# A change to a kernel

A Trainium2 kernel in raw Bass. Each change is traced through the code before it is run; then its result is given, and at the end why.

## The inputs

From the reference program:

~~~python
kernel_name = 'mk_cond_seq_d2_seqx_r4_d7c5d6'
~~~

The reference program's inputs, by name, type and shape:

~~~text
x: float32 [64, 64, 512]
itok_B_17_1546: int32 [64]
itok_B_1_2: int32 [64]
_lenS: int32 [64]
L0_cond_Wq: float32 [512, 512]
L0_cond_Wk: float32 [512, 512]
L0_cond_Wv: float32 [512, 512]
L0_cond_Wp: float32 [512, 512]
L0_cond_bp: float32 [512]
L0_cond_cW1: float32 [512, 2048]
L0_cond_cb1: float32 [2048]
L0_cond_cW2: float32 [2048, 512]
L0_cond_cb2: float32 [512]
L0_cond_mW1: float32 [1024, 2048]
L0_cond_mb1: float32 [2048]
L0_cond_mW2: float32 [2048, 512]
L0_cond_mb2: float32 [512]
L1_cond_W_down: float32 [3, 512, 256]
L1_cond_b_down: float32 [3, 256]
L1_cond_W_up: float32 [3, 256, 512]
L1_cond_b_up: float32 [3, 512]
L1_cond_gamma: float32 [3, 512]
L1_cond_beta: float32 [3, 512]
~~~

## The kernel

This version passes the check below. Parts that the changes do not touch are left out, as marked.

~~~python
from contextlib import ExitStack
import concourse.bass as bass
from concourse import mybir
P = 128
F32 = mybir.dt.float32
F32R = mybir.dt.float32r
I32 = mybir.dt.int32
ALU = mybir.AluOpType
ACT = mybir.ActivationFunctionType
AX_X = mybir.AxisListType.X
B, S, D = 64, 64, 512
H = 4 * D
R, KD = 3, 256
TOK = 512
NT = B * S // TOK
BT = TOK // S
DC = D // P
JH = H // P
NP = TOK // P
SCALE = float(D) ** -0.5
# ... lines 21 to 24 left out
P1, P5, P7, P6, P2, P4, P3 = range(7)
FORM = (0, 2, 4, 5, 1, 3, 6)
BANK = (0, 3, 2, 1, 0, 2, 3)
RHS = ({P1: (0, 1), P2: (2, 3), P3: (6, 7), P5: (8, 9), P7: (10, 11), P6: (12, 13), P4: (4, 5)},
       {P1: (0, 2), P2: (1, 3), P3: (4, 8), P5: (5, 9), P7: (6, 10), P6: (7, 11), P4: (12, 13)})
# ... lines 30 to 48 left out
PRE_X = (1, 1, 2, 1, 1, 1, 1, 0)
PRE_W = (1, 1, 1, 1, 1, 1, 1, 0)
def pre_block(Q, place):
    s, r = divmod(Q, 2 * NQ)
    q = r - NQ
    pre = PRE_X if s + 1 < NS else PRE_W
    if q < 0 or place < 3 - pre[q]:
        return None
    return 2 * DC * s + sum(pre[:q]) + place - (3 - pre[q])
LATE = B - 2 * BT
NG = 2 * R
NPAIR = B // 2 + R // 2
NSLOT = 2 * NPAIR
SLOTS_KNOWN = 8 + (2 * NG + 3) + NG + 11
UNROLL = 4
CB1, MB1, BP, CB2, MB2 = 0, JH, 2 * JH, 2 * JH + DC, 2 * JH + 2 * DC
NBIAS = 2 * JH + 3 * DC
def program(nc, xT, xk, w1c, w1m, w2c, w2m, wqT, wkT, wvT, wp, bias, target, role,
            wd, wu, bd, bu, gamma, beta, out):
# ... lines 68 to 73 stand in the diff
    ctx = ExitStack()
    with ctx:
        def sb(name, shape, dt=F32, on=ctx):
            return on.enter_context(nc.sbuf_tensor(name, shape, dt))
        def sem(name):
            return ctx.enter_context(nc.semaphore(name))
        def f32(ap):
            return ap.bitcast(F32)
        def hl(name, shape, on=ctx):
            return sb(name + "_hi", shape, F32R, on), sb(name + "_lo", shape, F32R, on)
        bias_sb = sb("bias_sb", [P, NBIAS])
        ident = sb("ident", [P, P])
        iota_p = sb("iota_p", [P, DC])
        iota_f = sb("iota_f", [P, NSLOT])
        ohb = sb("ohb", [P, DC, B])
        first_t = sb("first_t", [1, NPAIR], I32)
        second_t = sb("second_t", [1, NPAIR], I32)
        role_t = sb("role_t", [1, NPAIR], I32)
        bucol = sb("bucol", [P, R, DC])
        mhalf = sb("mhalf", [P, 1])
# ... lines 94 to 99 stand in the diff
        rinv = sb("rinv", [P, 1])
        pe_ = sb("p_exp", [P, P])
        pn = sb("p_norm", [P, P])
        tgt_i = sb("tgt_i", [P, B], I32)
        tgt_f = sb("tgt_f", [P, B])
        with ExitStack() as l1_rows:
            gam = sb("gam", [P, R, D], on=l1_rows)
            bet = sb("bet", [P, R, D], on=l1_rows)
            yo = sb("yo", [P, UNROLL, D], on=l1_rows)
            yg = sb("yg", [P, 2, D], on=l1_rows)
        w1_hi, w1_lo = hl("w1", [P, RING, D])
        wr = sb("w1_blocks", [P, 7, D])
        wd_st = wr[:, 0:6, :].rearrange("p (r h) n -> p r (h n)", h=2)
        w2_st = sb("w2_st", [P, 2, D])
        with ExitStack() as at_pre:
            pt_hl = sb("pt_hi_lo", [P, 2, P], F32R, at_pre)
            s_sb = sb("s_sb", [P, S], on=at_pre)
        pre_x = sb("pre_x", [P, TOK])
        pre_hi = sb("pre_hi", [P, TOK], F32R)
        with ExitStack() as sorting:
            role_i = sb("role_i", [B, 1], I32, sorting)
# ... lines 121 to 124 left out
            before = sb("before", [B, B], on=sorting)
# ... lines 126 to 137 left out
            slots = sb("slots", [1, 3, NPAIR, 2], on=sorting)
            empty = sb("empty", [1, NPAIR, 2], on=sorting)
            fill = sb("fill", [1, 3, NPAIR], on=sorting)
            pick = sb("pick", [1, 3, NPAIR], on=sorting)
# ... lines 142 to 158 left out
        f1 = sb("f1", [P, DC, TOK])
# ... lines 160 to 164 left out
        with ExitStack() as at_af:
            zr = sb("z_rest", [P, DC, TOK], on=at_af)
            zc = sb("z_cms", [P, DC, TOK], on=at_af)
            with ExitStack() as at_l1:
                wd_hi, wd_lo = hl("wd", [P, R, DC, KD], at_l1)
                zs = sb("zs", [P, 4, 2, DC, S], on=at_l1)
# ... lines 171 to 232 left out
        pt_mm, pt_hi_s, pt_lo_s = sem("pt_mm"), sem("pt_hi_ready"), sem("pt_lo_ready")
        o_mm, o_part, o_sum, o_hi, o_lo = sem("output_mm"), sem("output_part"), sem("output_summed"), sem("output_hi"), sem("output_lo")
        x2_in, zr_in, zc_in, zc2_in = sem("x_t2_for_sum"), sem("x_t1_for_z"), sem("c_t1_for_z"), sem("c_t2_for_z")
        rest_s, z1_s, z1_ready, z2_s, z2_ready = sem("z1_rest"), sem("z1_unclipped"), sem("z1_ready"), sem("z2_unclipped"), sem("z2_ready")
        z1_stored, z2_stored, last_stored = sem("z1_stored"), sem("z2_stored"), [sem("last_z1_stored"), sem("last_z2_stored")]
        const_in, const_s, pool_c = sem("constants_loaded"), sem("dve_constants"), sem("pool_constants")
        ohb_s, zero_p = sem("onehot_bias"), sem("p_exp_zeroed")
        qk_loaded = [sem(f"wq_wk_loaded{k}") for k in range(DC)]
        wv_loaded, wp_loaded = sem("wv_loaded"), sem("wp_loaded")
        qw_hi, qw_lo = sem("projection_hi"), sem("projection_lo")
        wa_mm, wa_out, wa_stored = sem("product_mm"), sem("product_out"), [sem("qk_stored"), sem("vp_stored")]
        sort_in, sort_v, sort_mm, sorted_s = sem("roles_loaded"), sem("sort_vector"), sem("sort_mm"), sem("order_ready")
        wd_loaded, wd_hi_s, wd_lo_s = sem("down_loaded"), sem("down_hi"), sem("down_lo")
        wu_in = sem("up_halves_in")
        brow_zero, row_in, bu_loaded = sem("bias_rows_zeroed"), sem("bias_rows_in"), sem("up_bias_loaded")
        gb_loaded, ones_s, mhalf_s = sem("gamma_beta_loaded"), sem("ones_ready"), sem("minus_half")
        zl = [sem(f"z_loaded{k}") for k in range(4)]
        zh_s, zl_s, zf_s = sem("z_hi_split"), sem("z_lo_split"), sem("z_plus_bias")
# ... lines 251 to 257 stand in the diff
            return bias_sb[:, col:col + 1]
        def slot_free(w):
            s, r = divmod(w - RING, QW)
            if r < DC:
                return proj_mm, 4 * DC * s + DC + r + 1
            if r < 2 * DC:
                return proj_mm, 4 * DC * (s + 1)
            if r < 2 * DC + NP_A:
                return plain_s, NP_A * s + (C12 if r < 2 * DC + 2 else C22) + 1
            q, k = divmod(r - 2 * DC - NP_A, 7)
            return prod[k], (2 * NQ - 1) * s + q + 1
        def width(g):
            return slice(0, D if g % 2 else D // 2)
        def raw_done(Q):
            s, r = divmod(Q, 2 * NQ)
            return 16 * (6 * NQ * s + (2 * (r + 1) if r < NQ else 2 * NQ + 4 * (r - NQ + 1)))
        block = ctx.enter_context(nc.Block())
        @block.sync
# ... lines 276 to 282 stand in the diff
            sp.dma_start(x_st2[:], xT[1]).then_inc(x_loaded, 16)
            sp.dma_start(role_i[:], role).then_inc(sort_in, 16)
            sp.dma_start(bias_sb[:], bias).then_inc(const_in, 16)
            with nc.allow_non_contiguous_dma("a table of 12 columns, once"):
                for r in range(R):
                    sp.dma_start(bucol[:, r, :], bu[0, r].rearrange("(c p) -> p c", p=P)).then_inc(bu_loaded, 16)
            sp.dma_start(tgt_i[:], target.to_broadcast([P, B])).then_inc(const_in, 16)
            sp.wait_ge(wa_out, DC)
            sp.dma_start(wa_dram[0:DC].rearrange("j p n -> p j n"), wr[:, 0:DC, :]).then_inc(wa_stored[0], 16)
            sp.wait_ge(wa_out, 2 * DC)
            sp.dma_start(wa_dram[DC:2 * DC].rearrange("j p n -> p j n"), h1_tile[:]).then_inc(wa_stored[1], 16)
            def load_wa(s, i):
                k = i % 6
                sp.dma_start(wr[:, k, :], wa_dram[i]).then_inc(wa_in[k], 16)
            def load_blocks(Q):
                q = Q % NQ
                for side in range(2):
                    rows = slice(2 * side, 2 * side + 2)
                    if Q % (2 * NQ) < NQ:
# ... lines 302 to 314 left out
            for s in range(NS):
# ... lines 316 to 327 left out
                for r in range(2 * NQ):
# ... lines 329 to 335 left out
                    elif r == 2 * NQ - 2 and s + 1 < NS:
# ... lines 337 to 339 left out
                    elif r == 2 * NQ - 2:
                        sp.dma_start(wd_st, wd.rearrange("p r k n -> p r (k n)")).then_inc(wd_loaded, 16)
                    if r == NQ - 1:
                        for i, c in enumerate(OB):
                            sp.wait_ge(c1_s, DC * s + i + 1)
                            sp.dma_start(cf_dram[2 * s, :, c, :], f1[:, c, :]).then_inc(c1_stored[c], 16)
                        for i, c in enumerate(OB):
                            sp.wait_ge(part_s, 4 * Q + i + 1)
                            sp.dma_start(cf_dram[2 * s + 1, :, c, :], f2[:, c, :]).then_inc(c2_stored[c], 16)
            def store_z(t, tile, stored):
                sp.dma_start(z_dram[t * BT:(t + 1) * BT].rearrange("b p f -> p b f"),
                            tile[:].rearrange("p c n -> p (c n)").rearrange("p (b f) -> p b f", b=BT)
                            ).then_inc(stored, 16)
            def batch_of(table, n):
                return sp.value_load(table[0:1, n:n + 1], min_val=0, max_val=B - 1)
            def load_z(n, slot):
                batches_ = [batch_of(table, n) for table in (first_t, second_t)]
                if n >= 4:
                    sp.wait_ge(zl_s, n - 3)
                    sp.wait_ge(zf_s, n - 3)
                for k, b in enumerate(batches_):
                    sp.dma_start(zs[:, slot, k, :, :].rearrange("p c s -> p (c s)"),
                                 z_dram[bass.ds(b, 1)].rearrange("o p f -> (o p) f")).then_inc(zl[slot], 16)
# ... lines 363 to 374 stand in the diff
            sp.wait_ge(pre_stored, 32 * (2 * DC * (NS - 1) + 2 * R + 1))
            load_z(0, 0)
            sp.wait_ge(brow_zero, 1)
            sp.dma_start(f32(brow[0:2]).rearrange("p r n -> p (r n)"), bd_dram).then_inc(row_in, 16)
            load_z(1, 1)
            for n in range(2, 4):
# ... lines 381 to 386 stand in the diff
                load_z(n + 4, n)
            def unit(m, u, load):
                if load:
                    load_z(m + 6, (u + 2) % 4)
                if m:
                    store_second(m - 1, u + UNROLL - 1)
            for m in range(NPAIR):
                if m == 4 * UNROLL + 1:
                    sp.wait_ge(last_stored[0], 16)
                    sp.wait_ge(last_stored[1], 16)
                unit(m, m, m + 6 < NPAIR)
                if m == 4:
                    sp.wait_ge(z1_ready, DC * NS)
                    store_z(NT - 2, h2_tile, last_stored[0])
# ... lines 401 to 409 stand in the diff
            nc.gpsimd.memset(before[:], 1.0).then_inc(pool_c, 1)
            nc.gpsimd.memset(mhalf[:], -0.5).then_inc(mhalf_s, 1)
            pool.wait_ge(pool_c, 2)
            pool.wait_ge(mhalf_s, 1)
            nc.gpsimd.affine_select(out=ident[:], in_=ident[:], compare_op=ALU.not_equal, fill=1.0,
                                    base=0, pattern=[[-1, P]], channel_multiplier=1).then_inc(pool_c, 1)
            nc.gpsimd.affine_select(out=before[:], in_=before[:], compare_op=ALU.is_gt, fill=0.0,
                                    base=0, pattern=[[1, B]], channel_multiplier=-1).then_inc(pool_c, 1)
            nc.gpsimd.iota(iota_p[:], pattern=[[P, DC]], base=0, channel_multiplier=1,
                           allow_small_or_imprecise_dtypes=True).then_inc(pool_c, 1)
            nc.gpsimd.iota(iota_f[:], pattern=[[1, NSLOT]], base=0, channel_multiplier=0,
                           allow_small_or_imprecise_dtypes=True).then_inc(pool_c, 1)
            nc.gpsimd.iota(even[:], pattern=[[2, B // 2]], base=0, channel_multiplier=0,
                           allow_small_or_imprecise_dtypes=True).then_inc(pool_c, 1)
            def load_x_halves(t):
                pool.dma_start(f32(xs[t % 2][:]), x_dram[t].rearrange("h p c n -> p h c n")).then_inc(x_in[t % 2], 16)
            def pass_block(b, src, hi, lo):
                if b:
                    pool.wait_ge(pre_stored, 32 * b)
# ... lines 429 to 452 left out
            for s in range(NS):
# ... lines 454 to 477 left out
                    load_x_halves(2 * s + 3)
                else:
                    pool.wait_ge(prod[P3], last)
                    nc.gpsimd.memset(f32(brow[:]), 0.0).then_inc(brow_zero, 1)
                pool.wait_ge(rest_s, DC * (s + 1))
                pool.dma_start(zc[:], cf_dram[2 * s + 1]).then_inc(zc2_in, 16)
                if s + 1 < NS:
                    pool.wait_ge(z1_ready, DC * (s + 1))
                    store_z(2 * s, h2_tile, z1_stored)
            def inverse_std(n, slot):
                pool.wait_ge(ve_s, n + 1)
                nc.gpsimd.tensor_tensor(rstd[:, slot:slot + 1], veps[:, slot:slot + 1], mhalf[:],
                                        ALU.pow).then_inc(rstd_s, 1)
            def store_first(n, u):
                b = pool.value_load(first_t[0:1, bass.ds(n, 1)], min_val=0, max_val=B - 1)
                dst = out[bass.ds(b, 1)].rearrange("o s d -> (o s) d")
                pool.wait_ge(yo_s, n + 1)
                pool.dma_start(dst, yo[0:S, u % UNROLL, :]).then_inc(a_stored[u % UNROLL], 16)
            inverse_std(0, 0)
# ... lines 497 to 504 stand in the diff
                    return k, pair.index(i)
        def place(k, h):
            buf, c = {P1: (f1, h), P2: (f1, h + 2), P3: (f2, h + 2), P5: (f1, h), P7: (f2, h), P6: (f2, h + 2),
                      P4: (f1, h + 2)}[k]
            return buf[:, c, :]
        def differences(i):
            return sum(table(1, n)[0] in (P5, P7, P6, P4) for n in range(i + 1))
        def hidden_src(Q, which):
            if which == C11:
                return GB[Q // NQ % 2][0][:]
            return {C21: f1[:, 1, :], C22: f1[:, 0, :], C12: pc[:, Q % 2, :]}[which]
        def hidden_dst(which):
            tile, j = {C11: (h1_hi, 0), C21: (h1_hi, 1), C12: (h2_hi, 0), C22: (h2_hi, 1)}[which]
            lo = h1_lo if tile is h1_hi else h2_lo
            return tile[:, j, :], lo[:, j, :]
        def half_f32(gi):
            if gi % (8 * NQ) < 4 or gi % (4 * NQ) == 0:
                return pc[:, 1 - gi % 2, :]
# ... lines 523 to 528 stand in the diff
                nc.scalar.copy(wk_hl[:, 0, k, :], f1[:, k, :]).then_inc(qw_hi, 1)
            act.wait_ge(wv_loaded, 16)
            act.wait_ge(wp_loaded, 16)
            act.wait_ge(qw_lo, 2 * DC)
            for k in range(DC):
                nc.scalar.copy(wv_hl[:, 0, k, :], h1_tile[:, k, :]).then_inc(qw_hi, 1)
                nc.scalar.copy(wp_hi[:, k, :], h2_tile[:, k, :]).then_inc(qw_hi, 1)
            def split_x(t):
                act.wait_ge(*((x_loaded, 16 * t) if t else (x0_loaded, 16)))
                for c in range(DC):
                    nc.scalar.copy(xs[t][:, 0, c, :], x_sts[t][:, c, :]).then_inc(x_hi_s, 1)
            def ring_hi(w, src, cols):
                if w >= RING:
                    act.wait_ge(*slot_free(w))
                nc.scalar.copy(w1_hi[:, w % RING, cols], src).then_inc(w1_hi_s, 1)
            def split_a(s, i):
                if s == 0:
                    act.wait_ge(wa_out, DC if i < DC else 2 * DC)
                    src = wr[:, i, :] if i < DC else h1_tile[:, i - DC, :]
# ... lines 548 to 555 left out
            def split_q(Q, k):
                cols = width(Q // NQ)
                if k in (0, 4, 5):
                    act.wait_ge(raw_in, raw_done(Q))
                else:
                    act.wait_ge(sums_s, 4 * (nth(Q) - 1) + {1: 2, 2: 1, 3: 3, 6: 4}[k])
                ring_hi(ring_q(Q, k), wr[:, FORM[k], cols], cols)
            def split_next(Q, k):
                s, r = divmod(Q, 2 * NQ)
                if r < 2 * NQ - 1:
                    split_q(Q + 1, k)
                elif s + 1 < NS:
                    split_a(s + 1, k)
            def split_w2(Q, j):
# ... lines 570 to 572 left out
                elif Q:
# ... lines 574 to 601 left out
            def gelu_plain(s, which):
# ... lines 603 to 608 left out
                elif s:
                    act.wait_ge(hlo_s, 4 * Q)
                gelu_of(Q, which, PLAIN[which][:])
            def form(g, i):
# ... lines 613 to 616 left out
                elif k == P3:
# ... lines 618 to 627 left out
            def quad(Q):
                q = Q % NQ
                if Q % (2 * NQ) == 1:
                    copy_p1(Q)
                    split_q(Q, P3)
                    gelu(Q, C11)
                elif q:
# ... lines 635 to 638 left out
                    split_q(Q, P3)
# ... lines 640 to 658 left out
            def softmax(m):
# ... lines 660 to 662 left out
                for k in range(2):
                    r = slice(k * S, (k + 1) * S)
# ... lines 665 to 685 left out
            def output(m):
# ... lines 687 to 692 left out
                for h in range(2):
                    act.wait_ge(o_mm, 2 * m + h + 1)
                    for c in range(2):
                        ins = nc.scalar.activation((f1, f2)[p // NP][:, 2 * h + c, cols], o_parts(o_bank(h))[:, c, 0],
                                                   ACT.Identity, bias=bcol(BP + 2 * h + c))
                    ins.then_inc(o_part, 1)
            def output_hi(m):
# ... lines 700 to 705 left out
                nc.scalar.copy(a_form[:, DC * t:DC * (t + 1), 0, cols], (f1, f2)[t][:, :, cols]).then_inc(o_hi, 1)
            def attention(s):
# ... lines 708 to 753 left out
                split_q(Q + 1, 0)
                form_a(s, 2)
                form_a(s, 3)
                split_q(Q + 1, 1)
                gelu_plain(s, C22)
                form_a(s, 4)
                form_a(s, 5)
                split_q(Q + 1, 2)
                split_q(Q + 1, 3)
                gelu_plain(s, C12)
                split_q(Q + 1, 4)
                split_q(Q + 1, 5)
                form_a(s, 6)
                form_a(s, 7)
            def stage_c(s):
                for q in range(1, NQ):
                    quad(2 * NQ * s + q)
                Q = 2 * NQ * s + NQ
                tail(Q - 1)
                for i in range(9):
                    form(2 * s + 1, i)
# ... lines 775 to 783 stand in the diff
                tail(2 * NQ * s + 2 * NQ - 1)
            def split_z(n, u):
                if n < 2:
                    act.wait_ge(bu_loaded, 16 * R)
                    act.wait_ge(sorted_s, 3)
                slot = u % 4
                act.wait_ge(zl[slot], (n - slot) * 8 + 32)
                src = zs[:, slot].rearrange("p k c s -> p c k s")
                nc.scalar.copy(z_hi[:, u % 2].rearrange("p c (k s) -> p c k s", k=2), src).then_inc(zh_s, 1)
                r = act.value_load(role_t[0:1, bass.ds(n, 1)], min_val=0, max_val=R - 1)
                for c in range(DC):
                    ins = nc.scalar.activation(zf[:, slot, c, :].rearrange("p (k s) -> p k s", k=2), src[:, c],
                                               ACT.Identity, bias=bucol[:, bass.ds(r, 1), c])
                ins.then_inc(zf_s, 1)
            split_x(0)
            for j in (1, 3):
                act.wait_ge(wa_mm, j + 1)
                nc.scalar.copy(wr[:, 0:DC, j * P:(j + 1) * P],
                               X[j][:].rearrange("p (j n) -> p j n", j=DC)).then_inc(wa_out, 1)
# ... lines 803 to 814 left out
                stage_m(s)
            act.wait_ge(prod[P3], (2 * NQ - 1) * NS)
            act.wait_ge(wd_loaded, 16)
            for j in range(R):
                nc.scalar.copy(wd_hi[:, j].rearrange("p k n -> p (k n)"), wd_st[:, j, :]).then_inc(wd_hi_s, 1)
            split_z(0, 0)
            split_z(1, 1)
            def gelu_pair(n, slot):
                act.wait_ge(d_mm, n + 1)
                nc.scalar.activation(hs[:, slot, :], d_ps[slot][:, 0:KD], ACT.Gelu).then_inc(hgelu_s, 1)
            def unit(n, u, z, d):
                act.wait_ge(ht_mm, n + 1)
                nc.scalar.copy(ht_hi[:, u % 2, :], ht_ps[u % 2][:, 0:KD]).then_inc(ht_hi_s, 1)
                if z:
                    split_z(n + 2, u + 2)
                if d:
                    gelu_pair(n + 1, (u + 1) % 2)
            gelu_pair(0, 0)
            for n in range(2):
# ... lines 834 to 844 stand in the diff
            nc.vector.memset(ones[:], 1.0).then_inc(const_s, 1)
            dve.wait_ge(pool_c, 7)
            def split_projection(n, lo, hi, src):
                dve.wait_ge(qw_hi, n + 1)
                nc.vector.tensor_tensor(lo, src, f32(hi), ALU.subtract).then_inc(qw_lo, 1)
            nc.vector.memset(ones2f[:], 1.0).then_inc(ones_s, 1)
            dve.wait_ge(ones_s, 1)
            nc.vector.tensor_copy(ones2[:], ones2f[:]).then_inc(ones_s, 1)
            for k in range(DC):
                split_projection(2 * k, t1[:, 1, k, :], t1[:, 0, k, :], f2[:, k, :])
                split_projection(2 * k + 1, wk_hl[:, 1, k, :], wk_hl[:, 0, k, :], f1[:, k, :])
            for k in range(DC):
                split_projection(2 * DC + 2 * k, wv_hl[:, 1, k, :], wv_hl[:, 0, k, :], h1_tile[:, k, :])
                split_projection(2 * DC + 2 * k + 1, wp_lo[:, k, :], wp_hi[:, k, :], h2_tile[:, k, :])
            def onehot_bias():
                dve.wait_ge(const_in, 32)
                nc.vector.tensor_copy(tgt_f[:], tgt_i[:]).then_inc(const_s, 1)
                dve.wait_ge(const_s, 2)
                for c in range(DC):
                    nc.vector.tensor_scalar(ohb[:, c, :], tgt_f[:], iota_p[:, c:c + 1], bcol(CB2 + c),
                                            ALU.is_equal, ALU.add).then_inc(ohb_s, 1)
# ... lines 866 to 870 left out
            def sort_groups():
                dve.wait_ge(sort_in, 16)
                link(nc.vector.tensor_copy(role_f[:], role_i[:]))
                link(nc.vector.tensor_scalar(role_f[:], role_f[:], 0.0, float(R - 1), ALU.max, ALU.min))
                link(nc.vector.tensor_copy(batch_f[:, 0:1], iota_p[0:B, 0:1]))
                link(nc.vector.memset(batch_f[:, 1:2], 1.0))
                link(nc.vector.tensor_copy(batch_f[:, 2:3], role_f[:]))
                link(nc.vector.tensor_scalar(group_f[:], batch_f[:, 0:1], float(LATE), float(R), ALU.is_ge, ALU.mult))
                link(nc.vector.tensor_tensor(group_f[:], group_f[:], role_f[:], ALU.add))
                link(nc.vector.tensor_scalar(onehot[:], iota_f[0:B, 0:NG], group_f[:], None, ALU.is_equal))
            def sort_halves():
                dve.wait_ge(sort_mm, 2)
                link(nc.vector.tensor_scalar(count[:, 0:R], sort_bank[0:B, NG:NG + R], -1.0, None, ALU.add))
                for r in range(NG):
                    if r == R:
                        link(nc.vector.scalar_tensor_tensor(out=spare[:], in0=half[:, 0:R], scalar=-2.0, in1=count[:, 0:R],
                                                            op0=ALU.mult, op1=ALU.add))
                        link(nc.vector.scalar_tensor_tensor(out=count[:, R:NG], in0=spare[:], scalar=1.0,
                                                            in1=sort_bank[0:B, NG + R:2 * NG], op0=ALU.add, op1=ALU.add))
                    link(nc.vector.tensor_scalar(flags[:], even[:], count[:, r:r + 1], None, ALU.is_lt))
                    link(nc.vector.reduce_sum(half[:, r:r + 1], flags[:], AX_X))
            def sort_starts():
                link(nc.vector.memset(start[:, 0:1], 0.0))
                for r in range(1, NG):
                    link(nc.vector.scalar_tensor_tensor(out=start[:, r:r + 1], in0=half[:, r - 1:r], scalar=2.0,
                                                        in1=start[:, r - 1:r], op0=ALU.mult, op1=ALU.add))
            def sort_slots():
                link(nc.vector.tensor_tensor(rank_r[:], sort_bank[0:B, 0:NG], start[:], ALU.add))
                link(nc.vector.scalar_tensor_tensor(out=rank_r[:, R:NG], in0=spare[:], scalar=1.0, in1=rank_r[:, R:NG],
                                                    op0=ALU.add, op1=ALU.add))
                link(nc.vector.scalar_tensor_tensor(out=moved[:], in0=half[:, 0:R], scalar=-2.0,
                                                    in1=sort_bank[0:B, 0:R], op0=ALU.mult, op1=ALU.add))
                link(nc.vector.tensor_scalar(moved[:], moved[:], 0.0, None, ALU.is_ge))
                link(nc.vector.tensor_tensor(shift[:], start[:, R:NG], start[:, 0:R], ALU.subtract))
                link(nc.vector.scalar_tensor_tensor(out=shift[:], in0=half[:, 0:R], scalar=-2.0, in1=shift[:],
                                                    op0=ALU.mult, op1=ALU.add))
                link(nc.vector.tensor_tensor(shift[:], shift[:], moved[:], ALU.mult))
                link(nc.vector.tensor_tensor(rank_r[:, 0:R], rank_r[:, 0:R], shift[:], ALU.add))
                link(nc.vector.tensor_tensor(rank_r[:], rank_r[:], onehot[:], ALU.mult))
                link(nc.vector.reduce_sum(rank[:], rank_r[:], AX_X))
                link(nc.vector.tensor_scalar(slot1[:], iota_f[0:B, :], rank[:], None, ALU.is_equal))
            def sort_pairs():
                dve.wait_ge(sort_mm, 3)
                link(nc.vector.tensor_copy(slots[:].rearrange("o v n k -> o (v n k)"), slots_bank[0:1, 64:64 + 3 * NSLOT]))
                link(nc.vector.tensor_scalar(empty[:], slots[:, 1], -1.0, 1.0, ALU.mult, ALU.add))
                for v, w in ((0, 0), (2, 1)):
                    link(nc.vector.tensor_scalar(fill[:, w], empty[:, :, 0], slots[:, v, 0, 0:1], None, ALU.mult))
                    link(nc.vector.tensor_tensor(pick[:, w], fill[:, w], slots[:, v, :, 0], ALU.add))
                link(nc.vector.tensor_tensor(fill[:, 2], empty[:, :, 1], pick[:, 0], ALU.mult))
                link(nc.vector.tensor_tensor(pick[:, 2], fill[:, 2], slots[:, 0, :, 1], ALU.add))
                nc.vector.tensor_copy(first_t[:], pick[:, 0]).then_inc(sorted_s, 1)
                nc.vector.tensor_copy(role_t[:], pick[:, 1]).then_inc(sorted_s, 1)
                nc.vector.tensor_copy(second_t[:], pick[:, 2]).then_inc(sorted_s, 1)
# ... lines 924 to 940 left out
            def split_q(Q, k):
                cols = width(Q // NQ)
                ring_lo(ring_q(Q, k), wr[:, FORM[k], cols], cols)
            def split_next(Q, k):
                s, r = divmod(Q, 2 * NQ)
                if r < 2 * NQ - 1:
                    split_q(Q + 1, k)
                elif s + 1 < NS:
                    split_a(s + 1, k)
            def weight_sums(Q):
# ... lines 951 to 955 left out
                nc.vector.tensor_tensor(a21, a21, a22, ALU.add).then_inc(sums_s, 1)
# ... lines 957 to 964 left out
            def batches(ap):
                return ap.rearrange("p (b s) -> p b s", s=S)
            def target_bias(t, c):
                return ohb[:, c, t * BT:(t + 1) * BT].unsqueeze(2).to_broadcast([P, BT, S])
            def part(Q, i):
# ... lines 970 to 973 left out
                if q:
                    dve.wait_ge(part_s, 4 * (Q - 1) + i + 1)
                    ins = nc.vector.tensor_tensor(f2[:, c, :], bank[:], f2[:, c, :], ALU.add)
                elif g % 2:
                    dve.wait_ge(x2_in, 16 * (s + 1))
                    ins = nc.vector.scalar_tensor_tensor(out=f2[:, c, :], in0=bank[:], scalar=bcol(MB2 + c),
                                                         in1=f2[:, c, :], op0=ALU.add, op1=ALU.add)
                else:
# ... lines 982 to 984 left out
                    ins = nc.vector.tensor_tensor(batches(f2[:, c, :]), batches(bank[:]), target_bias(2 * s + 1, c), ALU.add)
                ins.then_inc(part_s, 1)
            def cms1(s, i):
# ... lines 988 to 993 left out
                nc.vector.tensor_tensor(batches(f1[:, c, :]), batches(TB[0][c][:]), target_bias(2 * s, c),
                                        ALU.add).then_inc(c1_s, 1)
# ... lines 996 to 1002 left out
            def sum_p6(Q):
                dve.wait_ge(p1_s, nth(Q))
                dve.wait_ge(prod[P6], nth(Q))
                nc.vector.tensor_tensor(pc[:, Q % 2, :], pc[:, Q % 2, :], GB[Q // NQ % 2][1][:],
                                        ALU.add).then_inc(sum_s, 1)
            def sum_p7(Q):
# ... lines 1009 to 1013 left out
                nc.vector.tensor_tensor(f1[:, 0, :], pc[:, Q % 2, :], GB[Q // NQ % 2][2][:], ALU.add).then_inc(sum_s, 1)
            def block22(Q):
                dve.wait_ge(sum_s, sums_before(Q) + 2)
                dve.wait_ge(prod[P5], nth(Q))
                nc.vector.tensor_tensor(f1[:, 0, :], f1[:, 0, :], GB[Q // NQ % 2][3][:], ALU.add).then_inc(sum_s, 1)
            def block21(Q):
                dve.wait_ge(prod[P4], nth(Q))
                nc.vector.tensor_tensor(f1[:, 1, :], pc[:, Q % 2, :], GB[Q // NQ % 2][2][:], ALU.add).then_inc(sum_s, 1)
            def block12(Q):
                dve.wait_ge(prod[P3], nth(Q))
                nc.vector.tensor_tensor(pc[:, Q % 2, :], pc[:, Q % 2, :], GB[Q // NQ % 2][3][:],
                                        ALU.add).then_inc(sum_s, 1)
            def subtract(k, h):
                b11, b21, b12, b22 = f1[:, h, :], f1[:, h + 2, :], f2[:, h, :], f2[:, h + 2, :]
                out_, in0, in1 = {P5: (b11, b12, b11), P7: (b12, b22, b12), P6: (b22, b22, b11), P4: (b21, b21, b22)}[k]
                nc.vector.tensor_tensor(out_, in0, in1, ALU.subtract).then_inc(diff_s, 1)
            def difference(s, i):
                k, h = table(1, i)
                last_part, made = 4 * (2 * NQ * s + NQ - 1), 8 * (2 * s + 1)
                if k == P5:
                    dve.wait_ge(c1_stored[h], 16 * (s + 1))
                    dve.wait_ge(part_s, last_part + 1 + 2 * h)
                if k == P7:
                    dve.wait_ge(c2_stored[h], 16 * (s + 1))
                    dve.wait_ge(part_s, last_part + 2 + 2 * h)
                if k == P6:
                    dve.wait_ge(c2_stored[h + 2], 16 * (s + 1))
                    dve.wait_ge(diff_s, made + differences(RHS[1][P5][h]))
                if k == P4:
                    dve.wait_ge(c1_stored[h + 2], 16 * (s + 1))
                    dve.wait_ge(diff_s, made + differences(RHS[1][P6][h]))
                subtract(k, h)
# ... lines 1046 to 1066 left out
            def quad(Q):
# ... lines 1068 to 1078 left out
                if q:
                    split_q(Q, P3)
# ... lines 1081 to 1120 left out
            def row_max(m):
                dve.wait_ge(s_mm, m + 1)
                parts = s_parts(s_bank(m)).rearrange("p h n -> p n h")
                for k in range(2):
                    r = slice(k * S, (k + 1) * S)
# ... lines 1126 to 1130 left out
                nc.vector.tensor_scalar(nmx[:], mx[:], -SCALE, None, ALU.mult).then_inc(nmx_s, 1)
# ... lines 1132 to 1147 left out
            def output(m):
                p = m % (2 * NP)
                for h in range(2):
                    dst = (f1, f2)[p // NP][:, 2 * h:2 * h + 2, p % NP * P:(p % NP + 1) * P]
                    dve.wait_ge(o_part, 2 * m + h + 1)
                    nc.vector.tensor_tensor(dst, o_parts(o_bank(h))[:, :, 1], dst, ALU.add).then_inc(o_sum, 1)
            def output_lo(m):
# ... lines 1155 to 1158 left out
                nc.vector.tensor_tensor(part_[:, :, 1], (f1, f2)[t][:, :, cols], f32(part_[:, :, 0]),
# ... lines 1160 to 1165 left out
            def rest(s, c):
# ... lines 1167 to 1169 left out
                nc.vector.tensor_tensor(zr[:, c, :], zr[:, c, :], zc[:, c, :], ALU.add).then_inc(rest_s, 1)
            def z1_sum(s, c):
                dve.wait_ge(t1_mm, 2 * NQ * (s + 1))
                dve.wait_ge(rest_s, DC * s + c + 1)
                nc.vector.scalar_tensor_tensor(out=zr[:, c, :], in0=TB[1][c][:], scalar=bcol(MB2 + c),
                                               in1=zr[:, c, :], op0=ALU.add, op1=ALU.add).then_inc(z1_s, 1)
# ... lines 1176 to 1181 left out
            def z2_sum(s, c):
# ... lines 1183 to 1185 left out
                nc.vector.tensor_tensor(f2[:, c, :], f2[:, c, :], zc[:, c, :], ALU.add).then_inc(z2_s, 1)
# ... lines 1187 to 1190 left out
            def attention(s):
# ... lines 1192 to 1262 left out
                split_q(Q + 1, 0)
                form_a(s, 2)
                form_a(s, 3)
                split_q(Q + 1, 1)
# ... lines 1267 to 1271 left out
                split_q(Q + 1, 2)
                split_q(Q + 1, 3)
                difference_a(s, 6)
                difference_a(s, 7)
                split_q(Q + 1, 4)
                split_q(Q + 1, 5)
                form_a(s, 6)
                form_a(s, 7)
            def stage_c(s):
# ... lines 1281 to 1283 left out
                tail(Q)
                for i in range(DC):
                    cms1(s, i)
                for i in range(DC):
                    form(s, i)
                for i in range(DC):
                    part(Q, i)
                difference(s, 5)
                form(s, 4)
                difference(s, 6)
                form(s, 5)
                difference(s, 7)
                form(s, 6)
                difference(s, 9)
                form(s, 7)
                form(s, 8)
                difference(s, 10)
                form(s, 9)
                difference(s, 11)
# ... lines 1303 to 1314 stand in the diff
                tail(2 * NQ * s + 2 * NQ - 1)
            def split_z(n, u):
                dve.wait_ge(zh_s, n + 1)
                pair = (slice(None), u % 2)
                nc.vector.tensor_tensor(z_lo[pair].rearrange("p c (k s) -> p c k s", k=2),
                                        zs[:, u % 4].rearrange("p k c s -> p c k s"),
                                        f32(z_hi[pair]).rearrange("p c (k s) -> p c k s", k=2),
                                        ALU.subtract).then_inc(zl_s, 1)
            sort_groups()
            for j in (0, 2):
                dve.wait_ge(wa_mm, j + 1)
                nc.vector.tensor_copy(wr[:, 0:DC, j * P:(j + 1) * P],
                                      X[j][:].rearrange("p (j n) -> p j n", j=DC)).then_inc(wa_out, 1)
            for c in range(DC):
                split_x(0, c)
            for i in range(DC):
                split_a(0, i)
            sort_halves()
            for j in (0, 2):
# ... lines 1334 to 1367 left out
            def moments(n, slot):
                nc.vector.bn_aggr(mv[:, slot], st6[:]).then_inc(mv_s, 1)
                dve.wait_ge(mv_s, n + 1)
                nc.vector.tensor_scalar(veps[:, slot:slot + 1], mv[:, slot, 1:2], LN_EPS, None, ALU.add).then_inc(ve_s, 1)
            def of_role(table, r):
                return table[:, bass.ds(r, 1), :].rearrange("p o d -> p (o d)")
            def centre(n, u, r):
                if n == 0:
                    dve.wait_ge(gb_loaded, 32)
                nc.vector.scalar_tensor_tensor(out=yg[:, u % 2, :], in0=u_ps[u % 4][:], scalar=mv[:, u % 2, 0:1],
                                               in1=of_role(gam, r), op0=ALU.subtract, op1=ALU.mult).then_inc(yg_s, 1)
            def scale_shift(n, u, r, reuse):
                if reuse:
                    dve.wait_ge(b_stored[u % 4], (n - u % 4) * (16 // UNROLL))
                dve.wait_ge(yg_s, n + 1)
                dve.wait_ge(rstd_s, n + 1)
                nc.vector.scalar_tensor_tensor(out=yo[:, u % 4, :], in0=yg[:, u % 2, :], scalar=rstd[:, u % 2:u % 2 + 1],
                                               in1=of_role(bet, r), op0=ALU.mult, op1=ALU.add).then_inc(yo_s, 1)
            def unit(n, u, z, tail, reuse):
                if tail:
                    r = dve.value_load(role_t[0:1, bass.ds(n - 1, 1)], min_val=0, max_val=R - 1)
                    stats(n - 1, u - 1)
                    dve.wait_ge(st_s, n)
                dve.wait_ge(ht_hi_s, n + 1)
                nc.vector.tensor_tensor(ht_lo[:, u % 2, :], ht_ps[u % 2][:, 0:KD], f32(ht_hi[:, u % 2, :]),
                                        ALU.subtract).then_inc(ht_lo_s, 1)
                if tail:
                    moments(n - 1, (u - 1) % 2)
                    centre(n - 1, u - 1, r)
                if z:
# ... lines 1398 to 1403 stand in the diff
                    z1_sum(s, n + 2)
                elif n < 4:
                    z1_clip(s, 2 * n - 4)
                    z1_clip(s, 2 * n - 3)
                elif n < 4 + DC:
# ... lines 1409 to 1414 stand in the diff
            dve.wait_ge(st_s, NPAIR)
            moments(last, last % 2)
            centre(last, last, r)
            scale_shift(last, last, r, True)
        @block.tensor
        def _(pe):
            def mm3(ps, w, x, first, last, more=False):
                nc.tensor.matmul(ps, w[0], x[0], start=first, stop=False, skip_group_check=more)
                nc.tensor.matmul(ps, w[0], x[1], start=False, stop=False, skip_group_check=more)
                return nc.tensor.matmul(ps, w[1], x[0], start=False, stop=last, skip_group_check=more)
            def halves(tile, k, cols=slice(None)):
                return tile[:, 0, k, cols], tile[:, 1, k, cols]
            def ring(w, k):
                cols = slice(k * P, (k + 1) * P)
                return w1_hi[:, w % RING, cols], w1_lo[:, w % RING, cols]
            def weight_product(banks, lhs, rhs, ready, at={}):
                for k in range(DC):
                    if k in at:
                        at[k]()
# ... lines 1434 to 1456 left out
            def query(s, i):
# ... lines 1458 to 1460 left out
                elif i < 2:
# ... lines 1462 to 1477 left out
            def scores(m):
# ... lines 1479 to 1485 left out
                elif s:
# ... lines 1487 to 1502 left out
            def output(m):
# ... lines 1504 to 1508 left out
                elif p == 0:
# ... lines 1510 to 1519 left out
            def plain(s, which):
# ... lines 1521 to 1526 left out
                elif which == C12:
                    pe.wait_ge(v_lo_s, 2 * NP * (s + 1))
                elif s:
# ... lines 1530 to 1533 left out
                for i in range(2):
                    for h in range(2):
                        x = a_form[:, ((B12, RHS[0][P3]) if t else (RHS[0][P1], RHS[0][P2]))[i][h]]
# ... lines 1537 to 1603 left out
            def add_products(Q, js):
                sums = 5 * (nth(Q) - 1)
                for k, seen in ((P2, (p1_s, nth(Q))), (P4, (sum_s, sums + 2)), (P3, (sum_s, sums + 3))):
# ... lines 1607 to 1627 left out
            def second2(Q, Q_now):
# ... lines 1629 to 1632 left out
                for j in range(2):
                    for i in range(4):
                        if j == 0 and Q_now != Q:
                            pe.wait_ge(*seen[i])
                        elif j == 0:
# ... lines 1638 to 1647 left out
            def first_quad_m(s):
# ... lines 1649 to 1673 left out
                ring_ready(Q, P3)
                pe.wait_ge(sum_s, sums + 3)
                product(Q, P3, (0, 1, 2, 3))
# ... lines 1677 to 1695 left out
            def pair_role(n):
                return pe.value_load(role_t[0:1, bass.ds(n, 1)], min_val=0, max_val=R - 1)
            def rows(ap, r):
                return ap[:, bass.ds(r, 1)].rearrange("p o n -> p (o n)")
# ... lines 1700 to 1738 left out
            for n in range(NPAIR):
                if n + 1 < NPAIR:
                    r_next = pair_role(n + 1)
                turn(n, n)
                if n + 1 < NPAIR:
# ... lines 1744 to 1746 left out
def kernel(**inputs):
# ... lines 1748 to 1757 left out
    arrays = {
# ... lines 1759 to 1765 left out
        "wkT": rows(a["Wk"].T),
        "wvT": rows(a["Wv"].T),
        "wp": rows(a["Wp"]),
        "bias": np.concatenate([a[n].reshape(-1, P).T for n in ("cb1", "mb1", "bp", "cb2", "mb2")], axis=1),
# ... lines 1770 to 1780 left out
    args = [nc.dram_tensor(n, v.shape, mybir.dt.from_np(v.dtype), kind="ExternalInput").ap() for n, v in arrays.items()]
    out = nc.dram_tensor("out", (B, S, D), F32, kind="ExternalOutput").ap()
# ... lines 1783 to 1785 left out
~~~

## The check

Each version is built for the chip and then run in the instruction-level simulator with its race detector on. The run must end, and the outputs must be finite and agree with the reference within bounds. A version can fail by a data race, a semaphore race, a deadlock, NaN or inf, wrong values, a read of memory that it has not written, or a refusal by the build. The simulator fills memory that was never written with NaN and refuses most reads of bytes that still belong to an earlier tile. The race detector takes semaphore waits and drains, with what follows from them, as order. Queue order serves between TensorE's matmuls and transposes, except in the row-tile case below; on another engine it does not order a compute instruction's write after an earlier compute instruction's read, whatever the distance. It also counts as data races, when nothing orders them, two engines on one PSUM bank and 32-partition quadrant, reads included; two matmuls from different row tiles of one tiling mode into one bank and quadrant; and two Pool instructions in which different Q7 cores both read or both write the same 16 partitions, the cores being counted from each operand's start partition. A wait on an engine's compute instruction covers its earlier compute instructions. Most reads of SBUF or PSUM bytes last written under another tensor's name are refused, padding included.

## Change 1, to the kernel above

~~~diff
--- before.py
+++ after.py
@@ -68,6 +68,7 @@
     wa_dram = nc.dram_tensor("wa_blocks", (2 * DC, P, D), F32).ap()
     z_dram = nc.dram_tensor("z_by_batch", (B, P, DC * S), F32).ap()
     cf_dram = nc.dram_tensor("cms", (NT, P, DC, TOK), F32).ap()
+    last_dram = nc.dram_tensor("last_batches_row", (2, 1), F32).ap()
     wu_dram = nc.dram_tensor("wu_halves", (2, P, R * (KD // P) * D), F32).ap()
     bd_dram = nc.dram_tensor("bd_halves", (2, R * KD), F32).ap()
     x_dram = nc.dram_tensor("x_halves", (NT, 2, P, DC, TOK), F32).ap()
@@ -94,6 +95,9 @@
         ones2f = sb("ones2f", [P, P])
         ones2 = sb("ones2", [P, P], F32R)
         warm = sb("gelu_table", [P, 1])
+        last_b = sb("last_batches", [P, 1])
+        row_s = sb("row_in_batch", [P, 1])
+        last_rows = sb("last_rows", [P, 1], I32)
         mx = sb("mx", [P, 1])
         nmx = sb("nmx", [P, 1])
         rs = sb("rs", [P, 1])
@@ -251,7 +255,7 @@
         d_mm, hgelu_s, ht_mm, ht_hi_s, ht_lo_s = sem("down_mm"), sem("down_gelu"), sem("ht_mm"), sem("ht_hi_ready"), sem("ht_lo_ready")
         u_mm, st_s, mv_s, ve_s = sem("up_mm"), sem("stats"), sem("mean_var"), sem("var_eps")
         rstd_s, yg_s, yo_s = sem("rstd"), sem("times_gamma"), sem("row_ready")
-        last_a = sem("last_first_stored")
+        last_out, last_in, rows_s, last_pair = sem("last_batches_out"), sem("last_batches_in"), sem("last_rows_ready"), sem("last_pair_stored")
         a_stored = [sem(f"first_stored{k}") for k in range(UNROLL)]
         b_stored = [sem(f"second_stored{k}") for k in range(UNROLL)]
         def bcol(col):
@@ -276,7 +280,8 @@
         def _(sp):
             for k in range(DC):
                 sp.dma_start(f2[:, k, :], wqT[:, k, :]).then_inc(qk_loaded[k], 16)
-                sp.dma_start(f1[:, k, :], wkT[:, k, :]).then_inc(qk_loaded[k], 16)
+                if k:
+                    sp.dma_start(f1[:, k, :], wkT[:, k, :]).then_inc(qk_loaded[k], 16)
             sp.dma_start(h1_tile[:], wvT).then_inc(wv_loaded, 16)
             sp.dma_start(h2_tile[:], wp).then_inc(wp_loaded, 16)
             sp.dma_start(x_st[:], xT[0]).then_inc(x0_loaded, 16)
@@ -363,12 +368,11 @@
             def store_second(n, u):
                 b = batch_of(second_t, n)
                 dst = out[bass.ds(b, 1)].rearrange("o s d -> (o s) d")
-                if n == NPAIR - 1:
-                    sp.wait_ge(last_a, 16)
-                else:
-                    sp.wait_ge(a_stored[u % UNROLL], 16 * (n // UNROLL + 1))
+                sp.wait_ge(a_stored[u % UNROLL], 16 * (n // UNROLL + 1))
                 sp.dma_start(dst, yo[S:2 * S, u % UNROLL, :]).then_inc(b_stored[u % UNROLL], 16)
             sp.wait_ge(sorted_s, 3)
+            for k in range(2):
+                sp.dma_start(last_dram[k:k + 1], pick[0:1, 2 * k, NPAIR - 1:NPAIR]).then_inc(last_out, 16)
             sp.wait_ge(z1_stored, (NS - 1) * 16)
             sp.wait_ge(z2_stored, (NS - 1) * 16)
             sp.wait_ge(prod[P3], (2 * NQ - 1) * NS)
@@ -381,6 +385,9 @@
                 load_z(n, n)
             for h, half in enumerate((wu_hi, wu_lo)):
                 sp.dma_start(f32(half[:]).rearrange("p r k n -> p (r k n)"), wu_dram[h]).then_inc(wu_in, 16)
+            sp.wait_ge(last_out, 32)
+            for k in range(2):
+                sp.dma_start(last_b[k * S:(k + 1) * S, :], last_dram[k:k + 1].to_broadcast([S, 1])).then_inc(last_in, 16)
             sp.dma_start(gam[:], gamma.to_broadcast([P, R, D])).then_inc(gb_loaded, 16)
             sp.dma_start(bet[:], beta.to_broadcast([P, R, D])).then_inc(gb_loaded, 16)
             for n in range(2):
@@ -401,9 +408,8 @@
                 if m == 4 + 2 * DC:
                     sp.wait_ge(z2_ready, DC * NS)
                     store_z(NT - 1, h1_tile, last_stored[1])
-            store_second(NPAIR - 1, NPAIR - 1)
             for u in range(UNROLL):
-                sp.wait_ge(b_stored[u], 16 * ((NPAIR - 1 - u) // UNROLL + 1))
+                sp.wait_ge(b_stored[u], 16 * ((NPAIR - 2 - u) // UNROLL + 1))
         @block.gpsimd
         def _(pool):
             nc.gpsimd.memset(ident[:], 0.0).then_inc(pool_c, 1)
@@ -497,8 +503,13 @@
             for n in range(NPAIR - 1):
                 store_first(n, n)
                 inverse_std(n + 1, (n + 1) % 2)
+            pool.wait_ge(rows_s, 3)
+            pool.wait_ge(yo_s, NPAIR)
+            pool.indirect_dma_start(out.rearrange("b s d -> (b s) d"), bass.IndirectOffsetOnAxis(ap=last_rows[:], axis=0),
+                                    yo[:, (NPAIR - 1) % UNROLL, :], None).then_inc(last_pair, 16)
             for u in range(UNROLL):
                 pool.wait_ge(a_stored[u], 16 * ((NPAIR - 2 - u) // UNROLL + 1))
+            pool.wait_ge(last_pair, 16)
         def table(g, i):
             for k, pair in RHS[g % 2].items():
                 if i in pair:
@@ -523,6 +534,7 @@
             return f1[:, 2 + gi % 2, :]
         @block.scalar
         def _(act):
+            act.dma_start(f1[:, 0, :], wkT[:, 0, :]).then_inc(qk_loaded[0], 16)
             for k in range(DC):
                 act.wait_ge(qk_loaded[k], 32)
                 nc.scalar.copy(t1[:, 0, k, :], f2[:, k, :]).then_inc(qw_hi, 1)
@@ -775,9 +787,9 @@
                 copy_p1(Q)
                 for i in range(9, 12):
                     form(2 * s + 1, i)
+                split_q(Q, P3)
                 for i in range(12, NF):
                     form(2 * s + 1, i)
-                split_q(Q, P3)
             def stage_m(s):
                 for q in range(NQ, 2 * NQ):
                     quad(2 * NQ * s + q)
@@ -834,11 +846,6 @@
                 unit(n, n, True, True)
             for n in range(2, NPAIR):
                 unit(n, n, n + 2 < NPAIR, n + 1 < NPAIR)
-            b = act.value_load(first_t[0:1, NPAIR - 1:NPAIR], min_val=0, max_val=B - 1)
-            act.wait_ge(yo_s, NPAIR)
-            act.dma_start(out[bass.ds(b, 1)].rearrange("o s d -> (o s) d"),
-                          yo[0:S, (NPAIR - 1) % UNROLL, :]).then_inc(last_a, 16)
-            act.wait_ge(last_a, 16)
         @block.vector
         def _(dve):
             nc.vector.memset(pe_[:], 0.0).then_inc(zero_p, 1)
@@ -1303,12 +1310,12 @@
                 form(s, 10)
                 difference(s, 12)
                 form(s, 11)
+                difference(s, 13)
+                split_q(Q + 1, P3)
                 sum_p6(Q + 1)
                 sum_p7(Q + 1)
-                difference(s, 13)
                 form(s, 12)
                 form(s, 13)
-                split_q(Q + 1, P3)
             def stage_m(s):
                 for q in range(NQ, 2 * NQ):
                     quad(2 * NQ * s + q)
@@ -1398,6 +1405,14 @@
                     split_z(n + 2, u + 2)
                 if tail:
                     scale_shift(n - 1, u - 1, r, reuse)
+            def last_pair_rows():
+                nc.vector.tensor_scalar(row_s[:], iota_p[:, 0:1], float(S), -float(S), ALU.is_ge, ALU.mult).then_inc(rows_s, 1)
+                dve.wait_ge(rows_s, 1)
+                nc.vector.tensor_tensor(row_s[:], row_s[:], iota_p[:, 0:1], ALU.add).then_inc(rows_s, 1)
+                dve.wait_ge(rows_s, 2)
+                dve.wait_ge(last_in, 32)
+                nc.vector.scalar_tensor_tensor(out=last_rows[:], in0=last_b[:], scalar=float(S), in1=row_s[:],
+                                               op0=ALU.mult, op1=ALU.add).then_inc(rows_s, 1)
             for n in range(NPAIR):
                 unit(n, n, n + 2 < NPAIR, n > 0, n > UNROLL)
                 if n < 2:
@@ -1409,6 +1424,8 @@
                     z2_sum(s, n - 4)
                 elif n < 4 + 2 * DC:
                     z2_clip(s, n - 4 - DC)
+                elif n == 4 + 2 * DC:
+                    last_pair_rows()
             last = NPAIR - 1
             r = dve.value_load(role_t[0:1, last:last + 1], min_val=0, max_val=R - 1)
             stats(last, last)
~~~

### Trace

**Step 1. The hunks in order.**
- New DRAM `last_dram` (2,1).
- New SBUF `last_b`, `row_s` and `last_rows` (I32), each [P,1].
- Semaphore `last_a` goes; `last_out`, `last_in`, `rows_s`, `last_pair` come.
- SP no longer loads `f1[:, 0, :]`; the Scalar queue does, still on `qk_loaded[0]`.
- `store_second` loses its last-pair branch. SP copies two elements of `pick` to `last_dram` after `sorted_s`.
- SP later broadcasts `last_dram` into `last_b`.
- SP drops the store for pair NPAIR-1 and lowers its final counts.
- Pool stores the last pair with one indirect DMA from `yo`.
- Scalar `stage_c` puts `split_q(Q, P3)` before forms 12 and 13; the Scalar final store goes.
- Vector `stage_c` moves `difference(s, 13)` and `split_q(Q + 1, P3)` ahead of `sum_p6`/`sum_p7`.
- `last_pair_rows` runs at n = 12.

**Step 2. The wk load.** Can two queues share `qk_loaded[0]`? SP adds 16 for `f2[:, 0, :]` and Scalar adds 16 for `f1[:, 0, :]`. The wait is `act.wait_ge(qk_loaded[k], 32)`, the total of both. An intermediate value would prove nothing, as the Trainium skill's DMA page says, but only the full sum is used. The destinations are disjoint. No cycle arises, since the Scalar DMA is issued before Scalar's first wait.

**Step 3. Counts.** R = 3, so NPAIR = 32 + 1 = 33 and last = 32, `yo` slot 0.
- Second stores cover n = 0..31. Per u that is 8, and `(31 - u) // 4 + 1` gives 8 for u = 0..3, so SP's final waits can be met.
- First stores are n = 0..31 as well, and Pool's waits are unchanged.
- `store_second(31)` waits `a_stored[3] >= 128`, also met.
- No printed wait on `last_a` remains.

**Step 4. Index arithmetic.** `row_s` is first (p >= 64) * -64, then p is added: p=0 gives 0, p=63 gives 63, p=64 gives 0, p=127 gives 63. `last_rows` = 64*batch + row, at most 4095, exact in fp32. Waits `rows_s` 1 and 2 sit between the dependent Vector instructions. `last_b` is written in halves 0:64 and 64:128, and `last_in >= 32` is the full total. All operands are in SBUF from partition 0. SP waits `last_out >= 32` before reading `last_dram`, which orders the DRAM write before its read. Pool waits `rows_s >= 3`, so the offsets are complete.

**Step 5. The indirect store's source and target.** `yo_s >= 33` covers all of `yo[:, 0, :]`. Reuse of slot 0 is held by `b_stored[0] >= 32 * 4 = 128`, eight second stores (n = 0..28), each issued after its first store completed. If pair 32 is wholly empty, `fill` uses slot 0's batch, so pair 0's target is rewritten; pair 0's stores finished before `scale_shift(32)`, which closes that overlap.

If only the second place is empty, `second` = `first`, and indices repeat inside one DMA. The DMA page says one writer's data lands for a repeated row. Both halves hold the same batch under the same role, so either writer gives the same values. Stores of pairs 29 to 31 may still fly, but their batches differ from pair 32's real ones. How the detector sizes an indirect write is something the printed lines do not settle.

**Step 6. Order in stage_c, Scalar.** The P3 split now follows `copy_p1(Q)` and forms 9 to 11. Regular quads split P3 right after `copy_p1(Q)` too, so the wait for its slot does not rest on forms 12 and 13 by that pattern. RING's value is left out. Forms 12 and 13 feed P4 only. Ring order is unchanged, because P3 remains the last split of this quad.

**Step 7. Order in stage_c, Vector.** `difference(s, 13)` is P4 with h = 1: it writes `f1[:, 3, :]` and reads `f2[:, 3, :]`. `sum_p6` touches `pc`, and `sum_p7` writes `f1[:, 0, :]`: disjoint from that. Its waits are `c1_stored[3]` and the diff of P6, both earlier. `split_q(Q + 1, P3)` needs Scalar's hi half, which comes after Scalar form 11, fed by difference 11, already issued. Scalar needs nothing from `sum_p6` before that split in the printed lines. No cycle shows; `weight_sums`' position is left out.

**Step 8. The source of the new copy.** `sp.dma_start(last_dram[k:k + 1], pick[0:1, 2 * k, NPAIR - 1:NPAIR])` reads `pick`. Shape [1,3,33], rows 0 and 2: `first_t` comes from `pick[:, 0]` and `second_t` from `pick[:, 2]`, so the right elements are named. Is `pick` still alive there? It is allocated inside `with ExitStack() as sorting:` and passed through `on=sorting` in `pick = sb("pick", [1, 3, NPAIR], on=sorting)`. That stack closes before `f1 = sb("f1", ...)` at the outer level, so its bytes are given to later tensors. The tables read late, `first_t`, `second_t` and `role_t`, are outside it.

**Step 9. When the copy runs.** `sp.wait_ge(sorted_s, 3)` stands after SP's whole `for s in range(NS)` loop, whose loads and `cf_dram` stores wait on `c1_s` and `part_s` of every stage. NT = 8, with two tiles per stage. The sort finishes near the start. Between the two, all stages write their working tiles. `sorted_s` proves only that `pick` was once written; no printed wait keeps a successor tensor from overwriting it until `last_out`. Previously its last readers were Vector copies into the three tables. The successor cannot safely be `f1`: `role_i` and `before` are written at the start while wk lies in `f1`. It is some tensor from the left-out lines, idle until after the sort. If it is a stage working tile, it has been written by the time SP reads, and the bytes stand under another name. Were it a tile of the pair phase only, the late `last_out` wait on SP might not hold its first writer, which could give a race instead.

**Step 10. Weighing.** Counts, index arithmetic and the stage reorder close. What stands out is the late read of `pick` from a closed scope. Its successor is unseen, so certainty is limited. The likeliest first failure is a refused read of bytes now owned by another tensor; second comes a race on the same bytes, or one over the indirect store. The forecast is failure at the `last_dram` copy.

Verdict before the run: it reads memory that it has not written, or goes out of bounds (chance of passing: 36 in 100).

### Result

The version read memory that it had not written, or went out of bounds.

~~~text
RuntimeError: Attempt to read data for sbuf tensor pick (id: 63) accessed memory that's potentially conflicting with
  - w2_hi (line 78, 
~~~

## Trying a fix

Step 8 found the closed `sorting` scope, and step 9 the late read. The message names `pick` as the tensor read and `w2_hi` as a conflicting owner; id 63 belongs to `pick`, line 78 to `w2_hi`, and the list is cut after it. The copy needs the outer `first_t` and `second_t`, which are I32.

~~~diff
--- before.py
+++ after.py
@@ -69,5 +69,5 @@
     z_dram = nc.dram_tensor("z_by_batch", (B, P, DC * S), F32).ap()
     cf_dram = nc.dram_tensor("cms", (NT, P, DC, TOK), F32).ap()
-    last_dram = nc.dram_tensor("last_batches_row", (2, 1), F32).ap()
+    last_dram = nc.dram_tensor("last_batches_row", (2, 1), I32).ap()
     wu_dram = nc.dram_tensor("wu_halves", (2, P, R * (KD // P) * D), F32).ap()
     bd_dram = nc.dram_tensor("bd_halves", (2, R * KD), F32).ap()
@@ -372,6 +372,6 @@
                 sp.dma_start(dst, yo[S:2 * S, u % UNROLL, :]).then_inc(b_stored[u % UNROLL], 16)
             sp.wait_ge(sorted_s, 3)
-            for k in range(2):
-                sp.dma_start(last_dram[k:k + 1], pick[0:1, 2 * k, NPAIR - 1:NPAIR]).then_inc(last_out, 16)
+            for k, batch_table in enumerate((first_t, second_t)):
+                sp.dma_start(last_dram[k:k + 1], batch_table[0:1, NPAIR - 1:NPAIR]).then_inc(last_out, 16)
             sp.wait_ge(z1_stored, (NS - 1) * 16)
             sp.wait_ge(z2_stored, (NS - 1) * 16)
@@ -388,5 +388,5 @@
             sp.wait_ge(last_out, 32)
             for k in range(2):
-                sp.dma_start(last_b[k * S:(k + 1) * S, :], last_dram[k:k + 1].to_broadcast([S, 1])).then_inc(last_in, 16)
+                sp.dma_start(last_rows[k * S:(k + 1) * S, :], last_dram[k:k + 1].to_broadcast([S, 1])).then_inc(last_in, 16)
             sp.dma_start(gam[:], gamma.to_broadcast([P, R, D])).then_inc(gb_loaded, 16)
             sp.dma_start(bet[:], beta.to_broadcast([P, R, D])).then_inc(gb_loaded, 16)
@@ -504,5 +504,5 @@
                 store_first(n, n)
                 inverse_std(n + 1, (n + 1) % 2)
-            pool.wait_ge(rows_s, 3)
+            pool.wait_ge(rows_s, 4)
             pool.wait_ge(yo_s, NPAIR)
             pool.indirect_dma_start(out.rearrange("b s d -> (b s) d"), bass.IndirectOffsetOnAxis(ap=last_rows[:], axis=0),
@@ -1412,4 +1412,6 @@
                 dve.wait_ge(rows_s, 2)
                 dve.wait_ge(last_in, 32)
+                nc.vector.tensor_copy(last_b[:], last_rows[:]).then_inc(rows_s, 1)
+                dve.wait_ge(rows_s, 3)
                 nc.vector.scalar_tensor_tensor(out=last_rows[:], in0=last_b[:], scalar=float(S), in1=row_s[:],
                                                op0=ALU.mult, op1=ALU.add).then_inc(rows_s, 1)
~~~

The two tables outlive the sort, and `sorted_s` at 3 covers both. The integers land in `last_rows`, are converted into `last_b`, and `last_rows` is overwritten only after `rows_s` reaches 3; Pool then needs 4, the new total. No tile is added and no DMA casts. The main risk is a second fault that the early stop hid: the indirect store's extent against second stores in flight, or the reordered `stage_c`. Chance of passing: 66 in 100.

The patched version passed the check.

The patched version passed, so the printed lines hold together in the simulator; it was not run on a chip. The patch cures the fault: SP now reads tables that outlive the sort. The indirect store, the `stage_c` reorder and the wk load on the Scalar queue all stay. It gives up no part of the change and adds one Vector conversion with its wait. No hunk was tested alone, and no other printed late read of `pick` remains.

## Why change 1 failed

The deciding rule comes from the check: most reads of SBUF or PSUM bytes last written under another tensor's name are refused. A count on `sorted_s` shows that the sort has written its results, but it keeps no bytes of a closed stack. Before the change, the last printed readers of `pick` were the Vector copies into the three tables, inside the sort itself, and SP read only those tables.

A chip would likely be harmed too (not run): weight data would be taken for batch numbers, and the indirect store would scatter rows to wrong places. This is inferred: the lines that allocate and write `w2_hi` are left out, and it holds only if a new owner has written over those elements by then.

The trace in hindsight. The forecast of failure at the `last_dram` copy was right. Steps 8 and 9 decided it, and both hold. The counts hold as well: NPAIR 33, eight second stores per slot, `b_stored[0]` 32 * 4 = 128, row index at most 4095. Step 9 left the successor open between a refused read and a race; the run showed the refused read. Steps 6 and 7 rested partly on left-out lines (RING, `weight_sums`). The patched version keeps the stage reorder, the shared `qk_loaded[0]` and the indirect store, so the check accepts them together. Where an index is repeated, the store is sound by the DMA page only because both writers carry the same rows.

To carry over. When a change adds a late read of a scratch tensor, find the stack that it was allocated on and the tensors that may take its bytes once that stack is closed. The read must be ordered before their first writes to those bytes. The close itself is no event on the engines: the sort's own reads of `pick` also stand after it in the code, and they pass. A semaphore that counts the tensor's writer does not keep its bytes.
